# A change to a kernel

A Trainium2 kernel in Tile for eight cores. Each change is traced through the code before it is run; then its result is given, and at the end why.

## The inputs

From the reference program:

~~~python
kernel_name = 'mk_prb_d1_jaxref_r8_948615'
~~~

The reference program's inputs, by name, type and shape, before any split over the cores:

~~~text
L0_attn_x: bfloat16 [8, 512, 128]
L0_attn_Wq: bfloat16 [128, 128]
L0_attn_Wk: bfloat16 [128, 128]
L0_attn_Wv: bfloat16 [128, 128]
L0_ffn_gate_w: bfloat16 [32, 128]
L0_ffn_e_bias: bfloat16 [32]
L0_ffn_up_w: bfloat16 [32, 64, 128]
L0_ffn_down_w: bfloat16 [32, 128, 64]
L0_ffn_shared_up_w: bfloat16 [256, 128]
L0_ffn_shared_down_w: bfloat16 [128, 256]
~~~

## The kernel

This version passes the check below.

~~~python
import math
import numpy as np
import concourse.bass as bass
import concourse.tile as tile
from concourse import mybir
from concourse.masks import make_identity
from concourse.libnrt import (
    PhysicalAddress,
    get_dma_mask_from_physical,
    logical_to_physical_core_id,
)
F32 = mybir.dt.float32
BF16 = mybir.dt.bfloat16
AF = mybir.ActivationFunctionType
ALU = mybir.AluOpType
AX = mybir.AxisListType
ENG = mybir.EngineType
P = 128
NC_ = 4
H = 16
HD = 8
E = 32
NEG = -3.0e38
def input_shard_spec():
    return {"L0_attn_x": (("core_a", "core_b", "hbm"), None, None)}
def _tables():
    p = np.arange(P)
    mask = ((p % 32) // HD)[:, None] == np.arange(4)[None, :]
    theta = 1.0 / 10000.0 ** (np.arange(0, HD, 2, dtype=np.float64) / HD)
    ang = np.arange(8, dtype=np.float64)[:, None] * theta[None, :]
    g = np.concatenate(
        [(np.cos(ang) + np.sin(ang)) ** 2, (np.cos(ang) - np.sin(ang)) ** 2], axis=1
    ) / math.sqrt(HD)
    rope = np.tile(g, (1, H))
    tab = rope.T[:, :, None] * mask[:, None, :]
    return tab.reshape(P, 32).astype(np.float32)
def kernel(tc, ins, outs):
    nc = tc.nc
    x = ins["L0_attn_x"]
    out = outs[0]
    tab_d = nc.inline_tensor(_tables(), name="tabt")
    from contextlib import ExitStack
    with ExitStack() as st:
        cp = st.enter_context(tc.sbuf_pool(name="const", bufs=1))
        wp = st.enter_context(tc.sbuf_pool(name="work", bufs=3))
        pp = st.enter_context(tc.psum_pool(name="ps", bufs=1))
        def T(shape, dt, name):
            return cp.tile(shape, dt, name=name)
        recv = [T([P, 8, P], BF16, f"recv{c}") for c in range(NC_)]
        cc = st.enter_context(
            tc.collective(
                replica_groups=[list(range(8))],
                shared_outs=[r[:] for r in recv],
                sems=NC_,
            )
        )
        xs = T([P, NC_, P], BF16, "xs")
        nc.sync.dma_start(out=xs[:], in_=x[0].rearrange("(p c) d -> p c d", c=NC_))
        nc.scalar.preload_act_table_set("natural_log_exp_and_others")
        wk = T([P, P], BF16, "wk")
        wq = T([P, P], BF16, "wq")
        wv = T([P, P], BF16, "wv")
        nc.scalar.dma_start(out=wk[:], in_=ins["L0_attn_Wk"][:, :])
        nc.sync.dma_start(out=wq[:], in_=ins["L0_attn_Wq"][:, :])
        tab = T([P, 32], F32, "tab")
        nc.scalar.dma_start(out=tab[:], in_=tab_d[:, :])
        up = T([P, 16, P], BF16, "up")
        nc.sync.dma_start(
            out=up[:], in_=ins["L0_ffn_up_w"].rearrange("e i h -> (e i) h").rearrange("(p a) h -> p a h", a=16)
        )
        nc.scalar.dma_start(out=wv[:], in_=ins["L0_attn_Wv"][:, :])
        gw = T([E, P], BF16, "gw")
        nc.sync.dma_start(out=gw[:], in_=ins["L0_ffn_gate_w"][:, :])
        dn = T([P, E, 64], BF16, "dn")
        nc.sync.dma_start(out=dn[:], in_=ins["L0_ffn_down_w"].rearrange("e h i -> h e i"))
        su = T([P, 2, P], BF16, "su")
        nc.sync.dma_start(out=su[:], in_=ins["L0_ffn_shared_up_w"].rearrange("(p b) h -> p b h", b=2))
        identt = T([P, P], BF16, "ident")
        make_identity(nc, identt[:])
        ident = identt[:]
        vaug = T([P, NC_, H, HD + 1], BF16, "vaug")
        nc.gpsimd.memset(vaug[:, :, :, HD : HD + 1], 1.0)
        pid = nc.gpsimd.partition_id()
        rm = T([P, 4], F32, "rm")
        nc.gpsimd.tensor_copy(rm[:], tab[:, bass.ds(pid * 4, 4)])
        eb = T([P, E], BF16, "eb")
        nc.gpsimd.dma_start(
            out=eb[:], in_=ins["L0_ffn_e_bias"].rearrange("(o e) -> o e", o=1).to_broadcast([P, E])
        )
        sd = T([P, 2 * P], BF16, "sd")
        nc.gpsimd.dma_start(out=sd[:], in_=ins["L0_ffn_shared_down_w"][:, :])
        eps = T([P, 1], F32, "eps")
        nc.vector.memset(eps[:], 1e-5)
        lneps = T([P, 1], F32, "lneps")
        nc.vector.memset(lneps[:], 1e-20 / 2.5)
        ones = T([P, P], BF16, "ones")
        nc.vector.memset(ones[:], 1.0)
        def psum(tag, shape, dt, bufs):
            return pp.tile(shape, dt, tag=tag, name=tag, bufs=bufs)
        def tmp_ps(shape, dt):
            return psum("u", shape, dt, 2)
        ms = tc.manual_schedule(engines={ENG.PE, ENG.Activation, ENG.DVE, ENG.Pool})
        ms.__enter__()
        st6 = T([P, NC_, 6], F32, "st6")
        mv = T([P, NC_, 2], F32, "mv")
        lnv = T([P, NC_], F32, "lnv")
        rstd = T([P, NC_], F32, "rstd")
        xn = T([P, NC_, P], BF16, "xn")
        nc.vector.bn_stats(st6[:, 0, :], xs[:, 0, :])
        nc.vector.bn_aggr(mv[:, 0, :], st6[:, 0, :])
        nc.scalar.activation(lnv[:, 0:1], mv[:, 0, 1:2], AF.Ln, bias=eps[:])
        nc.scalar.activation(rstd[:, 0:1], lnv[:, 0:1], AF.Exp, scale=-0.5)
        for c in range(1, NC_):
            nc.vector.bn_stats(st6[:, c, :], xs[:, c, :])
        for c in range(1, NC_):
            nc.vector.bn_aggr(mv[:, c, :], st6[:, c, :])
        nc.scalar.activation(lnv[:, 1:4], mv[:, 1:4, 1], AF.Ln, bias=eps[:])
        nc.scalar.activation(rstd[:, 1:4], lnv[:, 1:4], AF.Exp, scale=-0.5)
        def xn_chunk(eng, c):
            eng.tensor_scalar(
                xn[:, c, :], xs[:, c, :], mv[:, c, 0:1], rstd[:, c : c + 1], ALU.subtract, ALU.mult
            )
        xn_chunk(nc.vector, 0)
        for c in range(1, NC_):
            xn_chunk(nc.gpsimd, c)
        xT_ps = tmp_ps([P, NC_, P], BF16)
        for c in range(NC_):
            nc.tensor.transpose(xT_ps[:, c, :], xs[:, c, :], ident)
        wT_ps = psum("y", [P, 3, P], BF16, 1)
        for j, w in enumerate((wk, wq, wv)):
            nc.tensor.transpose(wT_ps[:, j, :], w[:], ident)
        wT = T([P, 3, P], BF16, "wT")
        nc.scalar.copy(wT[:], wT_ps[:])
        xT = T([P, NC_ * P], BF16, "xT")
        nc.vector.tensor_copy(xT[:], xT_ps[:].rearrange("p c t -> p (c t)"))
        xnT = T([P, NC_ * P], BF16, "xnT")
        KT = T([P, NC_ * P], BF16, "KT")
        QT = T([P, NC_, P], BF16, "QT")
        Qm = [T([P, 4, P], BF16, f"Qm{c}") for c in range(NC_)]
        def chunk_T(c):
            ps = tmp_ps([P, P], BF16)
            nc.tensor.transpose(ps[:], xn[:, c, :], ident)
            dst = xnT[:, c * P : (c + 1) * P]
            if c == 0:
                nc.scalar.copy(dst, ps[:])
            else:
                nc.vector.tensor_copy(dst, ps[:])
        def chunk_proj(c):
            ps = psum("s", [P, 3, P], F32, 2) if c < 2 else tmp_ps([P, 3, P], F32)
            xc = xnT[:, c * P : (c + 1) * P]
            for j in range(2):
                nc.tensor.matmul(ps[:, j, :], wT[:, j, :], xc, start=True, stop=True)
            nc.tensor.matmul(ps[:, 2, :], xc, wT[:, 2, :], start=True, stop=True)
            return ps
        def chunk_evac(c, ps):
            kd = KT[:, c * P : (c + 1) * P]
            if c == 0:
                nc.scalar.copy(kd, ps[:, 0, :])
                for i in range(4):
                    if i < 2:
                        nc.scalar.mul(Qm[0][:, i, :], ps[:, 1, :], rm[:, i : i + 1])
                    else:
                        nc.vector.tensor_scalar(
                            Qm[0][:, i, :], ps[:, 1, :], rm[:, i : i + 1], None, ALU.mult
                        )
            else:
                nc.vector.tensor_copy(kd, ps[:, 0, :])
            nc.vector.tensor_copy(
                vaug[:, c, :, 0:HD], ps[:, 2, :].rearrange("p (h d) -> p h d", d=HD)
            )
            if c:
                nc.vector.tensor_copy(QT[:, c, :], ps[:, 1, :])
                for i in range(4):
                    nc.gpsimd.tensor_scalar(
                        Qm[c][:, i, :], QT[:, c, :], rm[:, i : i + 1], None, ALU.mult
                    )
        units = [(c, kt, jj) for c in range(NC_) for kt in range(NC_) for jj in range(2)]
        NU = len(units)
        s_t = {}
        p_t = {}
        o_t = {}
        tn = [None] * NC_
        def QK(n):
            if n >= NU:
                return
            c, kt, jj = units[n]
            s_t[n] = psum("s", [P, 2, 512], F32, 2)
            for k in range(2):
                j = jj * 2 + k
                nc.tensor.matmul(
                    s_t[n][:, k, :],
                    KT[32 * j : 32 * j + 32, kt * P : (kt + 1) * P],
                    Qm[c][32 * j : 32 * j + 32].rearrange("p i q -> p (i q)"),
                    start=True, stop=True,
                )
        def EXP(n):
            p_t[n] = wp.tile([P, 8, P], BF16, tag="pt", name="pt")
            nc.scalar.activation(
                p_t[n][:].rearrange("p i q -> p (i q)"), s_t[n][:].rearrange("p a b -> p (a b)"), AF.Exp
            )
        def PV(n):
            c, kt, jj = units[n]
            if n % 8 == 0:
                o_t[c] = psum("o", [P, H, HD + 1], F32, 1)
            o_ps = o_t[c]
            for k in range(8):
                h = jj * 8 + k
                nc.tensor.matmul(
                    o_ps[:, h, :], p_t[n][:, k, :], vaug[:, kt, h, :],
                    start=(n % 8 == 0 and k == 0), stop=(n % 8 == 7 and k == 7), skip_group_check=True,
                )
            if n % 8 == 7:
                rd = wp.tile([P, H], F32, tag="rd", name="rd")
                nc.vector.reciprocal(rd[:], o_ps[:, :, HD])
                tn[c] = T([P, H, HD], F32, f"tn{c}")
                nc.vector.tensor_tensor(
                    tn[c][:], o_ps[:, :, 0:HD], rd[:].unsqueeze(2).to_broadcast([P, H, HD]), ALU.mult
                )
        upT = T([P, 18, P], BF16, "upT")
        dnT = T([P, 18, P], BF16, "dnT")
        dflat = dn[:].rearrange("p e i -> p (e i)").rearrange("p (q a) -> p a q", a=16)
        sdv = sd[:].rearrange("p (q b) -> p b q", b=2)
        def wtrans(which, g):
            tp = tmp_ps([P, 6, P], BF16)
            for k in range(6):
                a = g * 6 + k
                if which == 0:
                    src = up[:, a, :] if a < 16 else su[:, a - 16, :]
                else:
                    src = dflat[:, a, :] if a < 16 else sdv[:, a - 16, :]
                nc.tensor.transpose(tp[:, k, :], src, ident)
            nc.vector.tensor_copy((dnT if which else upT)[:, g * 6 : g * 6 + 6, :], tp[:])
        B3 = [P, NC_, E]
        G = NC_ * 8
        gT = T([P, E], BF16, "gT")
        sg = T([P, E], F32, "sg")
        t1 = T(B3, F32, "t1")
        lg = T(B3, F32, "lg")
        en = T(B3, F32, "en")
        sc = T(B3, F32, "sc")
        sq = T(B3, F32, "sq")
        scb = T(B3, F32, "scb")
        mx = T([P, G, 2], F32, "mx")
        sm = T([P, G, 2], F32, "sm")
        gs = T([P, NC_, 8], F32, "gs")
        gsf = gs[:].rearrange("p c g -> p (c g)")
        g2 = T([P, G], F32, "g2")
        top = T([P, NC_, 8], F32, "top")
        rep = T([P, NC_, 8], F32, "rep")
        gm = T([P, NC_, 8], F32, "gm")
        msc = T(B3, F32, "msc")
        etop = T([P, NC_, 8], F32, "etop")
        erep = T(B3, F32, "erep")
        wsel = T(B3, F32, "wsel")
        ws = T([P, NC_], F32, "ws")
        lw = T([P, NC_], F32, "lw")
        wr = T([P, NC_], F32, "wr")
        cm = T(B3, BF16, "cm")
        cm4 = T([P, NC_, E, 4], BF16, "cm4")
        C = T([P, NC_ * P], BF16, "C")
        V = nc.vector
        def r_logits():
            gT_ps = tmp_ps([P, E], BF16)
            nc.tensor.transpose(gT_ps[:], gw[:], ident[0:E, 0:E])
            V.tensor_copy(gT[:], gT_ps[:])
            lg_ps = psum("o", [P, NC_ + 1, E], F32, 1)
            nc.tensor.matmul(lg_ps[:, NC_, :], ones[:], gT[:], start=True, stop=True)
            for c in range(NC_):
                nc.tensor.matmul(lg_ps[:, c, :], xT[:, c * P : (c + 1) * P], gT[:], start=True, stop=True)
            V.tensor_copy(sg[:], lg_ps[:, NC_, :])
            V.tensor_tensor(
                t1[:], sg[:].unsqueeze(1).to_broadcast(B3), mv[:, :, 0].unsqueeze(2).to_broadcast(B3), ALU.mult
            )
            V.tensor_tensor(t1[:], lg_ps[:, 0:NC_, :], t1[:], ALU.subtract)
            V.tensor_tensor(lg[:], t1[:], rstd[:].unsqueeze(2).to_broadcast(B3), ALU.mult)
            V.tensor_scalar(lg[:], lg[:], -80.0, None, ALU.max)
        def r_act():
            nc.scalar.activation(en[:], lg[:], AF.Exp, scale=-1.0)
            nc.scalar.activation(en[:], en[:], AF.Ln, bias=1.0)
            nc.scalar.activation(sc[:], en[:], AF.Exp, scale=-1.0)
            nc.scalar.activation(sq[:], en[:], AF.Exp, scale=-0.5)
        def r1():
            V.tensor_tensor(scb[:], sc[:], eb[:].unsqueeze(1).to_broadcast(B3), ALU.add)
        v4 = scb[:].rearrange("p c (g t w) -> p (c g) t w", t=2, w=2)
        def r2():
            V.tensor_tensor(mx[:], v4[:, :, :, 0], v4[:, :, :, 1], ALU.max)
            V.tensor_tensor(sm[:], v4[:, :, :, 0], v4[:, :, :, 1], ALU.add)
        def r3():
            V.tensor_tensor(gsf, mx[:, :, 0], mx[:, :, 1], ALU.add)
            V.tensor_tensor(g2[:], sm[:, :, 0], sm[:, :, 1], ALU.max)
        def r4():
            V.tensor_tensor(gsf, gsf, g2[:], ALU.max)
        def r5():
            for c in range(NC_):
                V.max(top[:, c, :], gs[:, c, :])
            V.memset(top[:, :, 4:8], NEG)
        def r6():
            for c in range(NC_):
                V.match_replace(rep[:, c, :], top[:, c, :], gs[:, c, :], NEG)
        def r7():
            V.tensor_scalar(gm[:], rep[:], NEG, None, ALU.is_equal)
        def r8():
            V.tensor_tensor(
                msc[:].rearrange("p c (g w) -> p c g w", w=4),
                scb[:].rearrange("p c (g w) -> p c g w", w=4),
                gm[:].unsqueeze(3).to_broadcast([P, NC_, 8, 4]),
                ALU.mult,
            )
        def r9():
            for c in range(NC_):
                V.max(etop[:, c, :], msc[:, c, :])
            V.memset(etop[:, :, 6:8], NEG)
        def r10():
            for c in range(NC_):
                V.match_replace(erep[:, c, :], etop[:, c, :], msc[:, c, :], NEG)
        def r11():
            V.scalar_tensor_tensor(wsel[:], erep[:], NEG, sc[:], ALU.is_equal, ALU.mult)
            V.scalar_tensor_tensor(sq[:], erep[:], NEG, sq[:], ALU.is_equal, ALU.mult)
        def r12():
            V.reduce_sum(ws[:], wsel[:], axis=AX.X)
        def r13():
            nc.scalar.activation(lw[:], ws[:], AF.Ln, scale=1.0 / 2.5, bias=lneps[:])
            nc.scalar.activation(wr[:], lw[:], AF.Exp, scale=-0.5)
        def r14():
            V.tensor_tensor(cm[:], sq[:], wr[:].unsqueeze(2).to_broadcast(B3), ALU.mult)
        def r15():
            V.tensor_copy(cm4[:], cm[:].unsqueeze(3).to_broadcast([P, NC_, E, 4]))
            C_ps = tmp_ps([P, NC_, P], BF16)
            for c in range(NC_):
                nc.tensor.transpose(
                    C_ps[:, c, :], cm4[:, c].rearrange("p e w -> p (e w)"), ident
                )
            V.tensor_copy(C[:], C_ps[:].rearrange("p c t -> p (c t)"))
        y_box = []
        r_box = {}
        def moe_y():
            y_ps = psum("y", [P, NC_, P], F32, 1)
            nc.tensor.matmul(
                y_ps[:].rearrange("p c d -> p (c d)"), ident, xs[:].rearrange("p c d -> p (c d)"),
                start=True, stop=False, skip_group_check=True,
            )
            y_box.append(y_ps)
        def moe_up(a):
            u = tmp_ps([P, 512], F32)
            nc.tensor.matmul(u[:], upT[:, a, :], xnT[:], start=True, stop=True)
            r = wp.tile([P, 512], BF16, tag="r", name="r")
            if a < 16:
                V.scalar_tensor_tensor(r[:], u[:], 0.0, C[:], ALU.max, ALU.mult)
            else:
                V.tensor_scalar(r[:], u[:], 0.0, None, ALU.max)
            h = wp.tile([P, 512], BF16, tag="h", name="h", bufs=5)
            nc.gpsimd.tensor_tensor(h[:], r[:], r[:], ALU.mult)
            r_box[a] = h
        def moe_down(a, last):
            h = r_box[a]
            for c in range(NC_):
                nc.tensor.matmul(
                    y_box[0][:, c, :], h[:, c * P : (c + 1) * P], dnT[:, a, :],
                    start=False, stop=(last and c == NC_ - 1), skip_group_check=True,
                )
        chunk_T(0)
        ps0 = chunk_proj(0)
        chunk_evac(0, ps0)
        r_logits()
        chunk_T(1)
        ps1 = chunk_proj(1)
        chunk_evac(1, ps1)
        QK(0)
        QK(1)
        jobs = [16, 17] + list(range(16))
        ups = {}
        downs = {}
        up_steps = [5, 6] + [8, 9, 10, 11, 12, 13, 15, 16, 17, 18, 20, 21, 22, 23, 25, 26]
        for a, n in zip(jobs, up_steps):
            ups.setdefault(n, []).append(a)
            downs.setdefault(n + 3, []).append(a)
        def chunk(c):
            def f():
                chunk_T(c)
                chunk_evac(c, chunk_proj(c))
            return f
        extras = {
            0: [r_act, chunk(2), r1],
            1: [chunk(3), r2, r3],
            2: [r4, lambda: wtrans(0, 2), r5, r6],
            3: [r7, lambda: wtrans(1, 2), r8, r9],
            4: [r10, lambda: wtrans(0, 0), r11, moe_y],
            5: [r12, lambda: wtrans(1, 0)],
            6: [r13, r14, r15, lambda: wtrans(0, 1)],
            7: [lambda: wtrans(1, 1)],
        }
        for n in range(NU):
            EXP(n)
            QK(n + 2)
            PV(n)
            for f in extras.get(n, []):
                f()
            for a in ups.get(n, []):
                moe_up(a)
            for a in downs.get(n, []):
                moe_down(a, a == jobs[-1])
        mine = []
        for c in range(NC_):
            m = T([P, P], BF16, f"mine{c}")
            V.tensor_tensor(m[:], tn[c][:].rearrange("p h d -> p (h d)"), y_box[0][:, c, :], ALU.add)
            mine.append(m)
        ms.__exit__(None, None, None)
        outv = out.rearrange("r (p c) d -> p r c d", c=NC_)
        for arm in tc.SwitchCoreId([ENG.Pool, ENG.SP], n=512):
            me = arm.logical % 8
            base = arm.logical - me
            phys = [logical_to_physical_core_id(base + r, arm.node_id_4) for r in range(8)]
            assert phys[me] == arm.pa.phys, (phys, me, arm.pa.phys)
            masks = [get_dma_mask_from_physical(phys[r], phys[0]) for r in range(8)]
            if me:
                pa = PhysicalAddress.from_phys(phys[0], node_id=arm.node_id_4)
                for c in range(NC_):
                    cc.remote_dma(
                        recv[c][:, me, :], mine[c][:], remote_sem=cc.sems[c],
                        pid=pa.pnc, routing_id=pa.rid, dma_engine_mask=masks[me],
                    )
            else:
                cc.wait_entry_barrier(synchronizes=[r[:] for r in recv])
                for c in range(NC_):
                    nc.sync.dma_start(out=outv[:, 0, c, :], in_=mine[c][:])
                    cc.wait_inc(
                        cc.sems[c], sum(bin(masks[r]).count("1") for r in range(1, 8)), acquire=[recv[c][:]]
                    )
                    nc.sync.dma_start(out=outv[:, 1:, c, :], in_=recv[c][:, 1:, :])
~~~

## The check

Each version is built for the chip and then run in the instruction-level simulator with its race detector on. The run must end, and the outputs must be finite and agree with the reference within bounds. A version can fail by a data race, a semaphore race, a deadlock, NaN or inf, wrong values, a read of memory that it has not written, or a refusal by the build. The simulator fills memory that was never written with NaN and refuses most reads of bytes that still belong to an earlier tile. Tile gives a tile its slot at its first write; tiles of one tag take their slots in the order in which the code first writes them, while other ready work may be reordered; a deadlock over slots is found when the kernel is built.

## Change 1, to the kernel above

~~~diff
--- before.py
+++ after.py
@@ -1,4 +1,5 @@
 import math
+import ml_dtypes
 import numpy as np
 import concourse.bass as bass
 import concourse.tile as tile
@@ -25,20 +26,22 @@
     return {"L0_attn_x": (("core_a", "core_b", "hbm"), None, None)}
 def _tables():
     p = np.arange(P)
-    mask = ((p % 32) // HD)[:, None] == np.arange(4)[None, :]
+    mask = ((p % 64) // HD)[:, None] == np.arange(8)[None, :]
     theta = 1.0 / 10000.0 ** (np.arange(0, HD, 2, dtype=np.float64) / HD)
     ang = np.arange(8, dtype=np.float64)[:, None] * theta[None, :]
     g = np.concatenate(
         [(np.cos(ang) + np.sin(ang)) ** 2, (np.cos(ang) - np.sin(ang)) ** 2], axis=1
     ) / math.sqrt(HD)
-    rope = np.tile(g, (1, H))
-    tab = rope.T[:, :, None] * mask[:, None, :]
-    return tab.reshape(P, 32).astype(np.float32)
+    rope = np.tile(g, (1, H)).T
+    tab = np.concatenate([rope[:, :, None], rope[:, :, None] * mask[:, None, :]], axis=2)
+    return tab.reshape(P, 72).astype(np.float32), np.repeat(mask, P, axis=1).astype(ml_dtypes.bfloat16)
 def kernel(tc, ins, outs):
     nc = tc.nc
     x = ins["L0_attn_x"]
     out = outs[0]
-    tab_d = nc.inline_tensor(_tables(), name="tabt")
+    tab_np, mask_np = _tables()
+    tab_d = nc.inline_tensor(tab_np, name="tabt")
+    mask_d = nc.inline_tensor(mask_np, name="maskt")
     from contextlib import ExitStack
     with ExitStack() as st:
         cp = st.enter_context(tc.sbuf_pool(name="const", bufs=1))
@@ -62,27 +65,29 @@
         wv = T([P, P], BF16, "wv")
         nc.scalar.dma_start(out=wk[:], in_=ins["L0_attn_Wk"][:, :])
         nc.sync.dma_start(out=wq[:], in_=ins["L0_attn_Wq"][:, :])
-        tab = T([P, 32], F32, "tab")
+        tab = T([P, 72], F32, "tab")
         nc.scalar.dma_start(out=tab[:], in_=tab_d[:, :])
+        nc.sync.dma_start(out=wv[:], in_=ins["L0_attn_Wv"][:, :])
+        gw = T([E, P], BF16, "gw")
+        nc.scalar.dma_start(out=gw[:], in_=ins["L0_ffn_gate_w"][:, :])
+        mask = T([P, 8, P], BF16, "mask")
+        nc.scalar.dma_start(out=mask[:], in_=mask_d.rearrange("p (i q) -> p i q", i=8))
         up = T([P, 16, P], BF16, "up")
         nc.sync.dma_start(
             out=up[:], in_=ins["L0_ffn_up_w"].rearrange("e i h -> (e i) h").rearrange("(p a) h -> p a h", a=16)
         )
-        nc.scalar.dma_start(out=wv[:], in_=ins["L0_attn_Wv"][:, :])
-        gw = T([E, P], BF16, "gw")
-        nc.sync.dma_start(out=gw[:], in_=ins["L0_ffn_gate_w"][:, :])
+        su = T([P, 2, P], BF16, "su")
+        nc.sync.dma_start(out=su[:], in_=ins["L0_ffn_shared_up_w"].rearrange("(p b) h -> p b h", b=2))
         dn = T([P, E, 64], BF16, "dn")
         nc.sync.dma_start(out=dn[:], in_=ins["L0_ffn_down_w"].rearrange("e h i -> h e i"))
-        su = T([P, 2, P], BF16, "su")
-        nc.sync.dma_start(out=su[:], in_=ins["L0_ffn_shared_up_w"].rearrange("(p b) h -> p b h", b=2))
         identt = T([P, P], BF16, "ident")
         make_identity(nc, identt[:])
         ident = identt[:]
         vaug = T([P, NC_, H, HD + 1], BF16, "vaug")
         nc.gpsimd.memset(vaug[:, :, :, HD : HD + 1], 1.0)
         pid = nc.gpsimd.partition_id()
-        rm = T([P, 4], F32, "rm")
-        nc.gpsimd.tensor_copy(rm[:], tab[:, bass.ds(pid * 4, 4)])
+        rm = T([P, 9], F32, "rm")
+        nc.gpsimd.tensor_copy(rm[:], tab[:, bass.ds(pid * 9, 9)])
         eb = T([P, E], BF16, "eb")
         nc.gpsimd.dma_start(
             out=eb[:], in_=ins["L0_ffn_e_bias"].rearrange("(o e) -> o e", o=1).to_broadcast([P, E])
@@ -110,33 +115,29 @@
         nc.vector.bn_aggr(mv[:, 0, :], st6[:, 0, :])
         nc.scalar.activation(lnv[:, 0:1], mv[:, 0, 1:2], AF.Ln, bias=eps[:])
         nc.scalar.activation(rstd[:, 0:1], lnv[:, 0:1], AF.Exp, scale=-0.5)
-        for c in range(1, NC_):
+        def xn_chunk(c):
+            nc.vector.tensor_scalar(
+                xn[:, c, :], xs[:, c, :], mv[:, c, 0:1], rstd[:, c : c + 1], ALU.subtract, ALU.mult
+            )
+        for c in (1, 2):
             nc.vector.bn_stats(st6[:, c, :], xs[:, c, :])
-        for c in range(1, NC_):
-            nc.vector.bn_aggr(mv[:, c, :], st6[:, c, :])
-        nc.scalar.activation(lnv[:, 1:4], mv[:, 1:4, 1], AF.Ln, bias=eps[:])
-        nc.scalar.activation(rstd[:, 1:4], lnv[:, 1:4], AF.Exp, scale=-0.5)
-        def xn_chunk(eng, c):
-            eng.tensor_scalar(
-                xn[:, c, :], xs[:, c, :], mv[:, c, 0:1], rstd[:, c : c + 1], ALU.subtract, ALU.mult
-            )
-        xn_chunk(nc.vector, 0)
-        for c in range(1, NC_):
-            xn_chunk(nc.gpsimd, c)
+        xn_chunk(0)
         xT_ps = tmp_ps([P, NC_, P], BF16)
         for c in range(NC_):
             nc.tensor.transpose(xT_ps[:, c, :], xs[:, c, :], ident)
         wT_ps = psum("y", [P, 3, P], BF16, 1)
-        for j, w in enumerate((wk, wq, wv)):
+        wT = T([P, 3, P], BF16, "wT")
+        for j, w in enumerate((wk, wq)):
             nc.tensor.transpose(wT_ps[:, j, :], w[:], ident)
-        wT = T([P, 3, P], BF16, "wT")
-        nc.scalar.copy(wT[:], wT_ps[:])
+        nc.vector.tensor_copy(wT[:, 0:2, :], wT_ps[:, 0:2, :])
+        nc.vector.bn_stats(st6[:, 3, :], xs[:, 3, :])
+        for c in range(1, NC_):
+            nc.vector.bn_aggr(mv[:, c, :], st6[:, c, :])
         xT = T([P, NC_ * P], BF16, "xT")
-        nc.vector.tensor_copy(xT[:], xT_ps[:].rearrange("p c t -> p (c t)"))
         xnT = T([P, NC_ * P], BF16, "xnT")
         KT = T([P, NC_ * P], BF16, "KT")
         QT = T([P, NC_, P], BF16, "QT")
-        Qm = [T([P, 4, P], BF16, f"Qm{c}") for c in range(NC_)]
+        Qm = [T([P, 8, P], BF16, f"Qm{c}") for c in range(NC_)]
         def chunk_T(c):
             ps = tmp_ps([P, P], BF16)
             nc.tensor.transpose(ps[:], xn[:, c, :], ident)
@@ -145,35 +146,36 @@
                 nc.scalar.copy(dst, ps[:])
             else:
                 nc.vector.tensor_copy(dst, ps[:])
-        def chunk_proj(c):
-            ps = psum("s", [P, 3, P], F32, 2) if c < 2 else tmp_ps([P, 3, P], F32)
+        def chunk_proj(c, js=(0, 1, 2), ps=None):
+            if ps is None:
+                ps = psum("s", [P, 3, P], F32, 2) if c < 2 else tmp_ps([P, 3, P], F32)
             xc = xnT[:, c * P : (c + 1) * P]
-            for j in range(2):
-                nc.tensor.matmul(ps[:, j, :], wT[:, j, :], xc, start=True, stop=True)
-            nc.tensor.matmul(ps[:, 2, :], xc, wT[:, 2, :], start=True, stop=True)
+            for j in js:
+                if j < 2:
+                    nc.tensor.matmul(ps[:, j, :], wT[:, j, :], xc, start=True, stop=True)
+                else:
+                    nc.tensor.matmul(ps[:, 2, :], xc, wT[:, 2, :], start=True, stop=True)
             return ps
-        def chunk_evac(c, ps):
+        def evac_k(eng, c, ps):
             kd = KT[:, c * P : (c + 1) * P]
-            if c == 0:
-                nc.scalar.copy(kd, ps[:, 0, :])
-                for i in range(4):
-                    if i < 2:
-                        nc.scalar.mul(Qm[0][:, i, :], ps[:, 1, :], rm[:, i : i + 1])
-                    else:
-                        nc.vector.tensor_scalar(
-                            Qm[0][:, i, :], ps[:, 1, :], rm[:, i : i + 1], None, ALU.mult
-                        )
+            if eng is nc.scalar:
+                eng.copy(kd, ps[:, 0, :])
             else:
-                nc.vector.tensor_copy(kd, ps[:, 0, :])
+                eng.tensor_copy(kd, ps[:, 0, :])
+        def evac_v(c, ps):
             nc.vector.tensor_copy(
                 vaug[:, c, :, 0:HD], ps[:, 2, :].rearrange("p (h d) -> p h d", d=HD)
             )
-            if c:
-                nc.vector.tensor_copy(QT[:, c, :], ps[:, 1, :])
-                for i in range(4):
-                    nc.gpsimd.tensor_scalar(
-                        Qm[c][:, i, :], QT[:, c, :], rm[:, i : i + 1], None, ALU.mult
-                    )
+        def evac_q(c, ps):
+            nc.vector.tensor_scalar(QT[:, c, :], ps[:, 1, :], rm[:, 0:1], None, ALU.mult)
+        def masks(c, lo, hi):
+            n = hi - lo
+            nc.vector.tensor_tensor(
+                Qm[c][:, lo:hi, :],
+                QT[:, c, :].unsqueeze(1).to_broadcast([P, n, P]),
+                mask[:, lo:hi, :],
+                ALU.mult,
+            )
         units = [(c, kt, jj) for c in range(NC_) for kt in range(NC_) for jj in range(2)]
         NU = len(units)
         s_t = {}
@@ -186,11 +188,10 @@
             c, kt, jj = units[n]
             s_t[n] = psum("s", [P, 2, 512], F32, 2)
             for k in range(2):
-                j = jj * 2 + k
                 nc.tensor.matmul(
                     s_t[n][:, k, :],
-                    KT[32 * j : 32 * j + 32, kt * P : (kt + 1) * P],
-                    Qm[c][32 * j : 32 * j + 32].rearrange("p i q -> p (i q)"),
+                    KT[64 * k : 64 * k + 64, kt * P : (kt + 1) * P],
+                    Qm[c][64 * k : 64 * k + 64, 4 * jj : 4 * jj + 4].rearrange("p i q -> p (i q)"),
                     start=True, stop=True,
                 )
         def EXP(n):
@@ -204,7 +205,7 @@
                 o_t[c] = psum("o", [P, H, HD + 1], F32, 1)
             o_ps = o_t[c]
             for k in range(8):
-                h = jj * 8 + k
+                h = 8 * (k // 4) + 4 * jj + k % 4
                 nc.tensor.matmul(
                     o_ps[:, h, :], p_t[n][:, k, :], vaug[:, kt, h, :],
                     start=(n % 8 == 0 and k == 0), stop=(n % 8 == 7 and k == 7), skip_group_check=True,
@@ -359,14 +360,32 @@
                     start=False, stop=(last and c == NC_ - 1), skip_group_check=True,
                 )
         chunk_T(0)
-        ps0 = chunk_proj(0)
-        chunk_evac(0, ps0)
-        r_logits()
+        nc.scalar.activation(lnv[:, 1:4], mv[:, 1:4, 1], AF.Ln, bias=eps[:])
+        nc.scalar.activation(rstd[:, 1:4], lnv[:, 1:4], AF.Exp, scale=-0.5)
+        ps0 = chunk_proj(0, (0, 1))
+        evac_k(nc.scalar, 0, ps0)
+        for i in range(4):
+            if i < 2:
+                nc.scalar.mul(Qm[0][:, i, :], ps0[:, 1, :], rm[:, 1 + i : 2 + i])
+            else:
+                nc.vector.tensor_scalar(
+                    Qm[0][:, i, :], ps0[:, 1, :], rm[:, 1 + i : 2 + i], None, ALU.mult
+                )
+        QK(0)
+        evac_q(0, ps0)
+        masks(0, 4, 8)
+        xn_chunk(1)
+        nc.tensor.transpose(wT_ps[:, 2, :], wv[:], ident)
+        nc.vector.tensor_copy(wT[:, 2, :], wT_ps[:, 2, :])
         chunk_T(1)
+        chunk_proj(0, (2,), ps0)
+        evac_v(0, ps0)
+        QK(1)
         ps1 = chunk_proj(1)
-        chunk_evac(1, ps1)
-        QK(0)
-        QK(1)
+        evac_k(nc.vector, 1, ps1)
+        evac_v(1, ps1)
+        nc.vector.tensor_copy(xT[:], xT_ps[:].rearrange("p c t -> p (c t)"))
+        evac_q(1, ps1)
         jobs = [16, 17] + list(range(16))
         ups = {}
         downs = {}
@@ -376,18 +395,25 @@
             downs.setdefault(n + 3, []).append(a)
         def chunk(c):
             def f():
+                xn_chunk(c)
                 chunk_T(c)
-                chunk_evac(c, chunk_proj(c))
+                ps = chunk_proj(c)
+                evac_k(nc.vector, c, ps)
+                evac_v(c, ps)
+                evac_q(c, ps)
             return f
         extras = {
-            0: [r_act, chunk(2), r1],
-            1: [chunk(3), r2, r3],
-            2: [r4, lambda: wtrans(0, 2), r5, r6],
-            3: [r7, lambda: wtrans(1, 2), r8, r9],
-            4: [r10, lambda: wtrans(0, 0), r11, moe_y],
-            5: [r12, lambda: wtrans(1, 0)],
-            6: [r13, r14, r15, lambda: wtrans(0, 1)],
-            7: [lambda: wtrans(1, 1)],
+            0: [chunk(2), r_logits],
+            1: [chunk(3), r_act, r1],
+            2: [r2, r3, lambda: wtrans(0, 2), r4, r5, r6, r7],
+            3: [lambda: wtrans(0, 0), r8, r9, r10],
+            4: [r11, r12, r13, lambda: masks(1, 0, 4), r14, r15],
+            5: [lambda: wtrans(1, 2), moe_y, lambda: masks(1, 4, 8)],
+            6: [lambda: wtrans(1, 0)],
+            7: [lambda: wtrans(0, 1)],
+            9: [lambda: wtrans(1, 1)],
+            10: [lambda: masks(2, 0, 8)],
+            17: [lambda: masks(3, 0, 8)],
         }
         for n in range(NU):
             EXP(n)
~~~

### Trace

1. The diff, hunk by hunk.
 - `_tables`: mask by `(p % 64) // HD` over 8 values; the table is [128, 72]; a bf16 mask [128, 1024] is new.
 - Loads: `tab` [P, 72], `wv` and `gw` change queues, new tile `mask` [P, 8, P], `su` before `dn`, `rm` [P, 9].
 - Norm: `xn_chunk` moves to VectorE and is spread out; `wT` is copied in two parts (PSUM tag "y"); the `xT` copy moves later (tag "u").
 - `Qm` grows to [P, 8, P]; `chunk_proj` takes `js` and `ps` (tags "s", "u"); evacuation is split into `evac_k`, `evac_v`, `evac_q`, `masks`.
 - `QK` uses 64-row slices; `PV` has a new head index.
 - Prologue: `QK(0)` and `QK(1)` move between the projections; `r_logits()` leaves the prologue.
 - `extras`: `r_logits` goes to step 0, and the router, transposes and masks move.

2. Table. `rope` is (128, 8) after `.T`. The concatenation gives (128, 8, 9), hence 72 columns. Core `pid` reads columns 9·pid to 9·pid+8; core 7 ends at column 71, in bounds. Column 0 is the plain factor and columns 1 to 8 are the masked ones. `rm[:, 1 + i : 2 + i]` for i = 0..3 therefore picks masks 0..3.

3. Heads. Are scores and values still paired? Row p holds head p // 8. For slice k, rows 64k to 64k+63 hold heads 8k to 8k+7, and mask index 4jj+i selects head 8k+4jj+i. The result lies at `p_t` index 4k+i. `h = 8 * (k // 4) + 4 * jj + k % 4`, for jj = 1 and index 6, gives 8+4+2 = 14; the score side gives k = 1, i = 2, head 8+4+2 = 14. They agree. Each score slice is 512 fp32, one bank, so the two row tiles write different banks, as the Trainium skill's PSUM page requires of row tiles.

4. Who writes `Qm`? `QK(0)` reads `Qm[0]` 0:4, written by two ScalarE `mul` and two VectorE operations before it. `QK(1)` reads 4:8, written by `masks(0, 4, 8)` before it. Chunk 1 is first read by `QK(8)` at step 6; the masks come at steps 4 and 5. Chunk 2 starts with `QK(16)` at step 14, its mask at 10; chunk 3 with `QK(24)` at step 22, its mask at 17. All are written first. The later list `masks = [...]` rebinds the name only after the loop has ended.

5. Tag "s", two slots. First writes in order: `ps0`, `s_t[0]`, `s_t[1]`, `ps1`, `s_t[2]`. Does `QK(1)` block for ever? It can take the slot of `ps0`, whose last reader is `evac_v(0, ps0)`, before it in the code and independent of it. `ps1` then needs `s_t[0]` released by `EXP(0)`. That stands later in the text but on ScalarE, where the preceding work is the statistics, the copies and the two `mul`; none of them waits on `ps1`. So `EXP(0)` runs and frees the slot. `s_t[2]` can take the slot of `ps1` after `evac_q(1, ps1)`, or that of `s_t[1]` after `EXP(1)`. No cycle here.

6. Tag "u", two slots. `xT_ps` keeps one until the late `xT` copy; `chunk_T(0)` and `chunk_T(1)` use the other in turn. The first is freed by the ScalarE copy, which waits only for its transpose. `chunk(2)` takes a slot for its projection too, and by then the `xT` copy stands ahead on VectorE. Closed.

7. Tag "y", one slot. `wT_ps` gets its third transpose late and is last read by the copy of `wT[:, 2, :]` in the prologue. `moe_y` first writes its tile at step 5. The order is sound, and Tile serialises the same-bank accesses.

8. Tag "o", one slot. Its users are `o_t[c] = psum("o", [P, H, HD + 1], F32, 1)` in `PV`, and, in `r_logits`, `lg_ps = psum("o", [P, NC_ + 1, E], F32, 1)`. No hunk touches either line. Before the change `r_logits()` ran ahead of the loop, so `lg_ps` came first and was freed by VectorE reads before `PV(0)`. Now the loop body is `EXP(n)`, `QK(n + 2)`, `PV(n)`, then the extras, and `0: [chunk(2), r_logits]`. At n = 0, `PV(0)` writes `o_t[0]` first and takes the only slot.

9. Can `o_t[0]` be released before `lg_ps` is written? Its accessors are `PV(0)` to `PV(7)`, then `nc.vector.reciprocal` and the multiply at `n % 8 == 7`. The release depends on them all. The eight score units of chunk 0 are n = 0..7, so seven more groups of matmuls are required.

10. Where do those stand? `ms = tc.manual_schedule(engines={ENG.PE, ...})` covers TensorE until after the loop, so its instructions keep their written order. On that queue the sequence is `PV(0)`, chunk 2 transposes and projections, the `gT` transpose, `nc.tensor.matmul(lg_ps[:, NC_, :], ...)`, and only then `QK(3)`, `PV(1)` and so on to `PV(7)`. The logits matmul needs the "o" slot; the slot needs `PV(7)`; `PV(7)` is behind the logits matmul. VectorE cannot help: the `reciprocal` waits on `PV(7)`, and `V.tensor_copy(sg[:], lg_ps[:, NC_, :])` stands ahead of it too.

11. Does any line break the cycle? The tag has `bufs` 1 in both calls, and the banks are spent: "s" takes 2×2, "u" 2, "y" 1, "o" 1, eight in all, the full count on the Trainium skill's PSUM page. A different first-write order within the tag is excluded, since `PV(0)` is written first. The cycle holds on every core.

12. Remaining places. `mask` adds 2 KiB and `Qm` 4 KiB per partition, small growth. `masks` is a bf16 VectorE multiply with both inputs starting at partition 0. `r_act` at step 1 follows `r_logits` at step 0, so its data order would be right.

13. Weighing. Arithmetic, head mapping and masks check out, and tags "s", "u" and "y" drain. The moved `r_logits` asks for the single "o" slot in the middle of chunk 0's accumulation, ahead of the matmuls that would end it on the same ordered queue. That is certain rather than dependent on timing, and it is met when slots are given out at the build. The forecast is a deadlock over the slot of tag "o".

Verdict before the run: it deadlocks (chance of passing: 5 in 100).

### Result

The version deadlocked.

~~~text
concourse.bass_interp.DeadlockException: Deadlock detected!
Tile o_280 (needed by I-281, InstMatmult from kernel.py::268) is waiting for a slot of tag 'o' (without tag= or offset=, a tile's tag is its name) of pool 'ps' (bufs=1); all of that tag's slots are held by o_257.
If the tiles on a line above must be live at the same time, raise bufs= for their tag or give some of them another tag.
Core 0, ins I-282, InstMatmult from kernel.py::270 deadlocked waiting for instruction I-281, InstMatmult from kernel.py::268 to start in instruction I-282
Core 0, ins I-283, InstMatmult from kernel.py::270 deadlocked waiting for instruction I-281, InstMatmult from kernel.py::268 to start in instruction I-283
Core 0, ins I-283, InstMatmult from kernel.py::270 deadlocked waiting for instruction I-282, InstMatmult from kernel.py::270 to start in instruction I-283
Core 0, ins I-284, InstMatmult from kernel.py::270 deadlocked waiting for instruction I-283, InstMatmult from kernel.py::270 to start in instruction I-284
Core 0, ins I-285, InstMatmult from kernel.py::270 deadlocked waiting for instruction I-281, InstMatmult from kernels/tile_own_4
~~~

## Trying a fix

Steps 8 to 11 found this fault: `o_280`, first written by I-281, is `lg_ps`; `o_257` is `o_t[0]`. The message's last line is cut. The logits need a free bank at step 0; tag "y" idles from the `wT[:, 2, :]` copy until `moe_y`.

~~~diff
--- before.py
+++ after.py
@@ -265,5 +265,5 @@
             nc.tensor.transpose(gT_ps[:], gw[:], ident[0:E, 0:E])
             V.tensor_copy(gT[:], gT_ps[:])
-            lg_ps = psum("o", [P, NC_ + 1, E], F32, 1)
+            lg_ps = psum("y", [P, NC_ + 1, E], F32, 1)
             nc.tensor.matmul(lg_ps[:, NC_, :], ones[:], gT[:], start=True, stop=True)
             for c in range(NC_):
~~~

Tag "y" is now first written as `wT_ps`, `lg_ps`, `y_ps`. The first is last read in the prologue, and the VectorE reads that free `lg_ps` wait on no later matmul, so `moe_y` at step 5 can proceed. `lg_ps` takes 640 bytes of one bank; the total stays eight. The remaining risk is a fault hidden by the deadlock, but the router, transposes and masks all precede their uses. Chance of passing: 92 in 100.

The patched version passed the check.

The pass confirms that the deadlock goes once the logits leave tag "o", and nothing else in the change had to be undone; the patched version was not run on a chip. The patch cures the fault. It gives up no part of the change; `moe_y` now also waits for the VectorE reads of `lg_ps`. Tag "u", through `tmp_ps`, would by the code be another place for `lg_ps`, since all readers of `lg_ps` stand in `r_logits`.

## Why change 1 failed

The deciding rule is in the code: tag "o" has one slot, and `manual_schedule` keeps TensorE's written order, so no other tile of that tag may have its first write on TensorE between `PV(0)` and `PV(7)`. Before the change the same `lg_ps` line was protected because `r_logits` ran before the loop and its VectorE reads freed the slot ahead of `PV(0)`.

On a chip. The build stops while the instructions are being ordered, so no program exists and nothing reaches a chip.

The trace in hindsight. The forecast was right, for the real cause. Step 10 decided it, resting on steps 8 and 9.

Recounted: table 8 × 9 = 72 columns; banks 4 + 2 + 1 + 1 = 8; mask 8 × 128 × 2 = 2048 bytes; `Qm` growth 4 × 1024 bytes; first reads of the later masks at steps 6, 14 and 22.

The failing build stopped before any output was computed, so it tested no values of steps 2 to 4 and at most the early slots of steps 5 to 7. The patched version differs only in the `lg_ps` line, so its pass supports, in the simulator, the head mapping, the mask timing and the slots of tags "s" and "u". Tag "y" passed with `lg_ps` as a third user between `wT_ps` and `y_ps`, an order that step 7 did not consider. No second fault showed.

To carry over. When a change moves a block past the first write of a long-lived tile, check whether any tile in the block shares a tag with it whose slots can all be held at that point, and whether the instructions that free a slot, or those that they wait on, come later on an engine whose order is kept.
